# A change to a kernel

A Trainium2 kernel in raw Bass. Each change is traced through the code before it is run; then its result is given, and at the end why.

## The inputs

The reference program's inputs, by name, type and shape:

~~~text
x: float32 [6250, 32]
src: int32 [200000]
dst: int32 [200000]
edge_attr_3: float32 [200000, 3]
edge_attr_32: float32 [200000, 32]
L0_gnn_W: float32 [512, 32]
L0_gnn_b: float32 [32]
L1_gnn_w: float32 [4, 32, 32]
L1_gnn_fc_w: float32 [1, 64]
L1_gnn_fc_b: float32 [1]
L1_gnn_bias: float32 [32]
L2_gnn_W1a: float32 [32, 128]
L2_gnn_b1a: float32 [128]
L2_gnn_W2a: float32 [128, 32]
L2_gnn_b2a: float32 [32]
L2_gnn_W1b: float32 [32, 128]
L2_gnn_b1b: float32 [128]
L2_gnn_W2b: float32 [128, 32]
L2_gnn_b2b: float32 [32]
L3_gnn_lin0_w: float32 [32, 32]
L3_gnn_lin0_b: float32 [32]
L3_gnn_en1_w: float32 [128, 32]
L3_gnn_en1_b: float32 [128]
L3_gnn_en2_w: float32 [1024, 128]
L3_gnn_en2_b: float32 [1024]
L3_gnn_conv_bias: float32 [32]
L3_gnn_gru_wih: float32 [96, 32]
L3_gnn_gru_whh: float32 [96, 32]
L3_gnn_gru_bih: float32 [96]
L3_gnn_gru_bhh: float32 [96]
~~~

## The kernel

This version passes the check below. Parts that the changes do not touch are left out, as marked.

~~~python
import concourse.bass as bass
from concourse import mybir
from contextlib import ExitStack
F32 = mybir.dt.float32
I32 = mybir.dt.int32
ALU = mybir.AluOpType
ACT = mybir.ActivationFunctionType
AXX = mybir.AxisListType.X
P = 128
D = 32
ROW = 40
W_SRC, W_DST, W_SLO, W_DLO, W_A3, W_A32 = 0, 1, 2, 3, 4, 7
NY = 16
HEADS = 4
EH = 128
STEPS = 6
U = 4
Q = 4
class Kit:
    pass
class Steps:
    def __init__(self, engine, sem, base=0):
        self.engine, self.sem, self.base, self.n = engine, sem, base, 0
    def __call__(self, instruction):
        self.n += 1
        instruction.then_inc(self.sem, 1)
        self.engine.wait_ge(self.sem, self.base + self.n)
    def turn(self, i, each):
        return Steps(self.engine, self.sem, self.base + self.n + i * each)
# ... lines 30 to 34 left out
    k.NB = (k.N + P - 1) // P
    k.NP = k.NB * P
    k.LASTN = k.N - (k.NB - 1) * P
    k.G = 7
# ... lines 39 to 45 left out
    k.TURNS = k.NT // body
    k.BC = (k.NT + P - 1) // P
    return k
def semaphores(k, ctx, prefix=""):
# ... lines 50 to 56 left out
def spread(vector, parts=P):
    return vector.rearrange("(a f) -> a f", a=1).to_broadcast([parts, vector.shape[0]])
def column(vector):
    return vector.rearrange("(p a) -> p a", a=1)
def zero_psum(k, flat, banks, done):
    for b in range(banks):
        last = k.nc.tensor.matmul(flat[:, b * 512:(b + 1) * 512], k.zeros[:, 0:P], k.zeros[:, :],
                                  start=True, stop=True)
    last.then_inc(done, 1)
def layernorm_relu(k, step, x, h, big, small, squares_summed, scaled):
# ... lines 67 to 70 left out
    step(v.tensor_tensor(h[:, :, :], x[:, :, :], small[:, 0, :].unsqueeze(2).to_broadcast(wide), ALU.subtract))
    step(v.tensor_tensor(big[:, :, :], h[:, :, :], h[:, :, :], ALU.mult))
    step(v.tensor_reduce(small[:, 1, :], big[:, :, :], AXX, ALU.add))
    v.tensor_scalar(small[:, 1, :], small[:, 1, :], 1.0 / D, 1e-5, ALU.mult, ALU.add).then_inc(squares_summed, 1)
    step.engine.wait_ge(scaled, 1)
    step(v.reciprocal(small[:, 1, :], small[:, 1, :]))
    step(v.tensor_tensor(h[:, :, :], h[:, :, :], small[:, 1, :].unsqueeze(2).to_broadcast(wide), ALU.mult))
# ... lines 78 to 81 left out
def load_and_prepare(k, a):
    nc = k.nc
    with ExitStack() as ctx:
        sb = lambda n, s, d=F32: ctx.enter_context(nc.sbuf_tensor(n, s, d))
        sem = semaphores(k, ctx)
        en1_rows = sb("en1_rows", [EH, D])
        en2_rows = sb("en2_rows", [P, D * D // P, EH])
# ... lines 89 to 98 left out
        tp = ctx.enter_context(nc.psum_tensor("prep_tp", [P, 4, 512], F32))
# ... lines 100 to 105 left out
        def _(sp):
            def load(out, in_):
                sp.dma_start(out, in_).then_inc(loaded, 16)
                n_loads[0] += 1
            load(en1_rows[:, :], a["L3_gnn_en1_w"])
            load(en2_rows[:, :, :], rows_of(a["L3_gnn_en2_w"]))
            load(gru_rows[:, 0, :], a["L3_gnn_gru_wih"])
            load(gru_rows[:, 1, :], a["L3_gnn_gru_whh"])
            load(lin_rows[:, :], a["L3_gnn_lin0_w"])
            load(w0_rows[:, :, :], a["L0_gnn_W"].rearrange("(i j) o -> i j o", i=D))
            load(gru_b[:, 0, :], spread(a["L3_gnn_gru_bih"]))
            load(gru_b[:, 1, :], spread(a["L3_gnn_gru_bhh"]))
            load(fc[:, :], a["L1_gnn_fc_w"].to_broadcast([D, 2 * D]))
            load(w1_rows[:, :, :], a["L1_gnn_w"].rearrange("h f o -> f h o"))
            load(k.b0[:, :], spread(a["L0_gnn_b"]))
            load(k.w1[:, :], a["L1_gnn_w"].rearrange("h f o -> (h f) o"))
            load(k.fcb[:, :], spread(a["L1_gnn_fc_b"]))
            load(k.b1[:, :], spread(a["L1_gnn_bias"]))
            for n, s in enumerate("ab"):
                load(k.w2in[:, n, :], a[f"L2_gnn_W1{s}"])
                load(k.b2in[:, n:n + 1], column(a[f"L2_gnn_b1{s}"]))
                load(k.w2out[:, n, :], a[f"L2_gnn_W2{s}"])
# ... lines 128 to 134 stand in the diff
            load(k.X[0:k.LASTN, k.NB - 1, :], a["x"][(k.NB - 1) * P:k.N, :])
        @block.scalar
        def _(act):
            layernorm_root(k, act, small, squares_summed, scaled)
# ... lines 139 to 146 left out
        def _(pool):
# ... lines 148 to 150 left out
            step(nc.gpsimd.memset(k.zeros[:, :], 0.0))
            step = Steps(pool, consts)
            step(nc.gpsimd.iota(k.iota[:, :], [[1, P]], base=0, channel_multiplier=0,
                                allow_small_or_imprecise_dtypes=True))
            step(nc.gpsimd.memset(k.ident[:, :], 0.0))
            step(nc.gpsimd.memset(k.ones[:, :], 1.0))
            step(nc.gpsimd.affine_select(out=k.ident[:, :], in_=k.ident[:, :], compare_op=ALU.not_equal,
                                         fill=1.0, base=0, pattern=[[-1, P]], channel_multiplier=1))
            step(nc.gpsimd.affine_select(out=k.below[:, :], in_=k.ones[:, :], compare_op=ALU.is_gt,
                                         fill=0.0, base=0, pattern=[[1, P]], channel_multiplier=-1))
        @block.tensor
        def _(pe):
# ... lines 163 to 165 left out
            for c in range(8):
                flip(tp[:, c // 4, c % 4 * P:c % 4 * P + P], en2_rows[:, c, :], k.ident[:, :])
            flip(tp[0:D, 2, 0:EH], en1_rows[:, :], k.ident[:, :])
            for s in range(2):
                flip(tp[0:D, 2, P + s * 96:P + s * 96 + 96], gru_rows[:, s, :], k.ident[0:96, 0:96])
            flip(tp[0:D, 3, 0:D], lin_rows[:, :], k.ident[0:D, 0:D]).then_inc(turned, 1)
        @block.vector
        def _(dve):
# ... lines 174 to 176 left out
            v.memset(k.rgru[:, :], 0.0).then_inc(x_cleared, 1)
            dve.wait_ge(loaded, 16 * n_loads[0])
            step(v.tensor_copy(k.w0[:, :].rearrange("i (o j) -> i j o", j=NY), w0_rows[:, :, :]))
            for s in range(2):
                step(v.tensor_tensor(w1_fc[:, :, :], w1_rows[:, :, :],
                                     fc[:, s * D:s * D + D].unsqueeze(1).to_broadcast([D, HEADS, D]), ALU.mult))
                step(v.tensor_reduce(k.wa[:, s * HEADS:(s + 1) * HEADS], w1_fc[:, :, :], AXX, ALU.add))
            step(v.tensor_tensor(k.gate_b[:, 0:2 * D], gru_b[:, 0, 0:2 * D], gru_b[:, 1, 0:2 * D], ALU.add))
            step(v.tensor_copy(k.gate_b[:, 2 * D:4 * D].rearrange("p (s f) -> p s f", s=2), gru_b[:, :, 2 * D:3 * D]))
# ... lines 186 to 192 stand in the diff
            step(v.tensor_copy(k.rgru[D:2 * D, 3 * D:4 * D], tp[0:D, 2, P + 96 + 2 * D:P + 192]))
            step(v.tensor_copy(k.lin[:, :], tp[0:D, 3, 0:D]))
def place_edges(k, a):
    nc = k.nc
    T1 = k.TC + 1
    with ExitStack() as ctx:
        sb = lambda n, s, d=F32: ctx.enter_context(nc.sbuf_tensor(n, s, d))
        sem = semaphores(k, ctx)
# ... lines 201 to 209 left out
        last = sb("last", [P, 2, k.NB])
# ... lines 211 to 215 left out
        sums = ctx.enter_context(nc.psum_tensor("count_sums", [P, 2, 2, P], F32))
        loaded, cleared, counted, summed = sem("keys_in"), sem("keys_cleared"), sem("counted"), sem("summed")
# ... lines 218 to 220 left out
        def _(sp):
            sp.wait_ge(cleared, 1)
# ... lines 223 to 232 left out
        def _(pool):
            step = Steps(pool, numbered)
            step(nc.gpsimd.iota(tile_no[:, :], [[P, k.BC]], base=0, channel_multiplier=1,
                                allow_small_or_imprecise_dtypes=True))
        @block.tensor
        def _(pe):
            pe.wait_ge(counted, 1)
            for s in range(2):
                nc.tensor.matmul(sums[:, s, 0, 0:k.NB], k.ones[:, :], count[:, s, :], start=True, stop=True)
                done = nc.tensor.matmul(sums[:, s, 1, 0:k.NB], k.below[:, :], count[:, s, :], start=True, stop=True)
            done.then_inc(summed, 1)
        @block.vector
        def _(dve):
# ... lines 246 to 248 left out
            v.memset(keys[:, :, k.TC:T1], k.NB * P).then_inc(cleared, 1)
# ... lines 250 to 298 left out
def sort_edges(k, a):
# ... lines 300 to 303 left out
    with ExitStack() as ctx:
        sb = lambda n, s, d=F32: ctx.enter_context(nc.sbuf_tensor(n, s, d))
        sem = semaphores(k, ctx)
# ... lines 307 to 311 left out
        packed, free, put, cleared = sem("packed"), sem("rows_free"), sem("placed"), sem("rows_cleared")
# ... lines 313 to 318 left out
        def _(sp):
            sp.dma_start(attr3[:, 0:k.TC, :], a["edge_attr_3"][0:k.TC * P, :].rearrange("(p t) f -> p t f", p=P)).then_inc(loaded, 16)
            sp.dma_start(attr3[0:k.REM, k.TC, :], a["edge_attr_3"][k.TC * P:k.E, :]).then_inc(loaded, 16)
            sp.wait_ge(cleared, 2)
# ... lines 323 to 330 left out
        def _(dve):
            v = nc.vector
            for h in range(2):
                v.memset(rows[h][:, :, :], 0.0).then_inc(cleared, 1)
            dve.wait_ge(cleared, 2)
# ... lines 336 to 371 left out
def read_sorted(k):
    nc = k.nc
    C = k.NT // Q // Q
    with ExitStack() as ctx:
        sb = lambda n, s, d=F32: ctx.enter_context(nc.sbuf_tensor(n, s, d))
        sem = semaphores(k, ctx)
# ... lines 378 to 385 left out
        used, steps, made, stored = sem("sorted_used"), sem("read_steps"), sem("harm_made"), sem("harm_stored")
# ... lines 387 to 398 left out
        def _(act):
            with act.Fori(0, n // 2) as i:
                for h in range(2):
                    act.wait_ge(squared, 2 * i + h + 1)
                    nc.scalar.activation(t[:, :, 0], t[:, :, 0], ACT.Sqrt).then_inc(rooted, 1)
                    act.wait_ge(made, 2 * i + h + 1)
# ... lines 405 to 408 left out
        def _(dve):
# ... lines 410 to 414 left out
            with dve.Fori(0, n // 2) as i:
                for h in range(2):
# ... lines 417 to 463 left out
                    last.then_inc(made, 1)
                    dve.wait_ge(made, c + 1)
                    assert step.n == K
def project_nodes(k, name, src, rhs, width, sinks, sink, finish=None, store=None):
    nc, G = k.nc, k.G
    with ExitStack() as ctx:
        sb = lambda n, s, d=F32: ctx.enter_context(nc.sbuf_tensor(f"{name}_{n}", s, d))
        pb = lambda n, s: ctx.enter_context(nc.psum_tensor(f"{name}_{n}", s, F32))
        sem = semaphores(k, ctx, f"{name}_")
# ... lines 473 to 497 left out
        def _(act):
            act.sem_inc(multiplied, 1)
            with act.Fori(0, k.NG) as g:
                act.wait_ge(turned, g + 2)
                act.wait_ge(multiplied, g + 1)
                nc.scalar.activation(flat[:, :], turned_ps[:, 0:G * P], ACT.Copy).then_inc(flattened, 1)
# ... lines 504 to 525 left out
def harmonic_table(k):
    nc, G = k.nc, k.G
    with ExitStack() as ctx:
        sb = lambda n, s, d=F32: ctx.enter_context(nc.sbuf_tensor(n, s, d))
        sem = semaphores(k, ctx)
# ... lines 531 to 557 left out
        def _(act):
            with act.Fori(0, k.NG) as g:
                act.wait_ge(turned, g + 2)
                act.wait_ge(taken, g * G + 6)
                nc.scalar.activation(flat[:, :], turned_ps[:, 0:G * P], ACT.Copy).then_inc(flattened, 1)
# ... lines 563 to 577 left out
def gather(k, pool, s, c, q, free, copied, started, index, table, into, landed, before=0):
# ... lines 579 to 583 left out
    for u in range(U):
        g.indirect_dma_start(into[q][:, u, :], None, table,
                             bass.IndirectOffsetOnAxis(ap=index[q][:, u:u + 1], axis=0)).then_inc(landed[q], 16)
def one_hot_away(k, s, c, hot, near):
    for u in range(U):
        last = k.nc.scalar.activation(hot[:, u, :], k.iota[:, :], ACT.Abs, bias=k.neglo[s][:, bass.ds(c * U + u, 1)])
    last.then_inc(near, 1)
# ... lines 591 to 595 left out
def harmonic_layer(k):
    nc, s = k.nc, 1
    with ExitStack() as ctx:
        sb = lambda n, sh, d=F32: ctx.enter_context(nc.sbuf_tensor(n, sh, d))
        pb = lambda n, sh: ctx.enter_context(nc.psum_tensor(n, sh, F32))
        sem = semaphores(k, ctx)
        index = [sb(f"h_index{q}", [P, U], I32) for q in range(Q)]
        got = [sb(f"h_got{q}", [P, U, NY * D]) for q in range(Q)]
        harm = [sb(f"h_harm{q}", [P, U, NY]) for q in range(Q)]
        attr = [sb(f"h_attr{q}", [P, U, D]) for q in range(Q)]
        hot = [sb(f"h_hot{q}", [P, U, P]) for q in range(Q)]
        msg = [sb(f"h_msg{q}", [P, U, D]) for q in range(Q)]
# ... lines 608 to 611 left out
        sums = pb("h_sums", [P, 2048])
        turned_ps = [pb(f"h_turned_ps{h}", [D, U * P]) for h in range(2)]
        hidden_ps = [pb(f"h_hidden_ps{h}", [P, U * P]) for h in range(2)]
        free, copied, started = sem("h_free"), sem("h_copied"), sem("h_started")
        landed, base = k.landed, k.landed_base
        loaded = [sem(f"h_loaded{q}") for q in range(Q)]
        stored = [sem(f"h_stored{q}") for q in range(Q)]
        near, made, flipped, flat = sem("h_near"), sem("h_made"), sem("h_flipped"), sem("h_flat")
        hidden_done, hidden_made, multiplied, msg_made = sem("h_hid_done"), sem("h_hid_made"), sem("h_multiplied"), sem("h_msg_made")
# ... lines 621 to 637 left out
        def _(act):
            for q in range(Q):
                act.sem_inc(stored[q], 16)
            with act.Fori(0, k.TURNS) as i:
                for q in range(Q):
# ... lines 643 to 646 left out
                    nc.scalar.activation(turned[q % 2][:, :], turned_ps[q % 2][:, :], ACT.Copy).then_inc(flat, 1)
                    act.wait_ge(near, c + 1)
                    one_hot_of(k, hot[q]).then_inc(made, 1)
# ... lines 650 to 658 left out
        def _(pe):
            pe.sem_inc(free, Q)
            zero_psum(k, sums, 4, steps)
            with pe.Fori(0, k.TURNS) as i:
                for q in range(Q):
# ... lines 664 to 671 left out
                    pe.wait_ge(made, c + 1)
                    pe.wait_ge(msg_made, c + 3)
# ... lines 674 to 678 left out
        def _(dve):
            v = nc.vector
            dve.sem_inc(msg_made, 2)
            with dve.Fori(0, k.TURNS) as i:
                for q in range(Q):
                    c = i * Q + q
                    dve.wait_ge(msg_made, c + 1)
                    dve.wait_ge(landed[q], i * (16 * U) + (base + 16 * U))
# ... lines 687 to 693 left out
                    v.tensor_reduce(msg[q][:, :, :].rearrange("p u o -> p (u o)"),
                                    product[q % 2][:, :, :].rearrange("p u (o j) -> p (u o) j", j=NY), AXX, ALU.add).then_inc(msg_made, 1)
# ... lines 696 to 701 left out
def attention_tables(k):
    nc = k.nc
    with ExitStack() as ctx:
        sb = lambda n, s, d=F32: ctx.enter_context(nc.sbuf_tensor(n, s, d))
        sem = semaphores(k, ctx)
# ... lines 707 to 711 left out
        steps, ready, turned, reduced, spread_s, stored = (sem(f"at_{n}") for n in ("steps", "ready", "turned", "reduced", "spread", "stored"))
# ... lines 713 to 715 left out
        def _(dve):
# ... lines 717 to 721 left out
            v.tensor_reduce(least[:, 0:1], moved[:, :, :].rearrange("p b h -> p (b h)"), AXX, ALU.min).then_inc(ready, 1)
            dve.wait_ge(turned, 1)
            v.tensor_reduce(row[:, 0:1], ps[0:1, 0:P], AXX, ALU.min).then_inc(reduced, 1)
# ... lines 725 to 730 left out
        def _(pe):
            pe.wait_ge(ready, 1)
            nc.tensor.transpose(ps[0:1, 0:P], least[:, 0:1], k.ident[:, :]).then_inc(turned, 1)
# ... lines 734 to 741 left out
def attention_maxima(k):
    nc, s = k.nc, 0
    with ExitStack() as ctx:
        sb = lambda n, sh, d=F32: ctx.enter_context(nc.sbuf_tensor(n, sh, d))
        sem = semaphores(k, ctx)
        index = [sb(f"m_index{q}", [P, U], I32) for q in range(Q)]
        got = [sb(f"m_got{q}", [P, U, HEADS]) for q in range(Q)]
        hot = [sb(f"m_hot{q}", [P, U, P]) for q in range(Q)]
# ... lines 750 to 752 left out
        free, copied, started = sem("m_free"), sem("m_copied"), sem("m_started")
        landed, base = k.landed, k.landed_base
        near, made, diag_made, spread_s, taken, kept = (sem(f"m_{n}") for n in ("near", "made", "diag_made", "spread", "taken", "kept"))
# ... lines 756 to 762 left out
        def _(act):
            with act.Fori(0, k.TURNS) as i:
                for q in range(Q):
# ... lines 766 to 768 left out
                    act.wait_ge(near, c + 1)
                    one_hot_of(k, hot[q]).then_inc(made, 1)
        @block.tensor
        def _(pe):
            pe.sem_inc(free, Q)
            with pe.Fori(0, k.TURNS) as i:
                for q in range(Q):
                    c = i * Q + q
                    pe.wait_ge(made, c + 1)
# ... lines 778 to 784 left out
        def _(dve):
            v = nc.vector
            def keep(i, q):
                c, half = i * Q + q, q % 2
                dve.wait_ge(free, c + 1 + Q)
                v.tensor_reduce(best[half][:, :], spread_ps[half][:, :, :].rearrange("p u (h e) -> p (u h) e", h=HEADS),
                                AXX, ALU.max).then_inc(taken, 1)
# ... lines 792 to 797 left out
            def turn(i, first=False):
                for q in range(Q):
                    dve.wait_ge(landed[q], i * (16 * U) + (base + 16 * U))
                    wide = [P, U * HEADS, P]
                    v.tensor_tensor(diag[q % 2][:, :, :, :].rearrange("p u h e -> p (u h) e"),
                                    k.ident[:, :].unsqueeze(1).to_broadcast(wide),
                                    got[q][:, :, :].rearrange("p u h -> p (u h)").unsqueeze(2).to_broadcast(wide),
                                    ALU.mult).then_inc(diag_made, 1)
# ... lines 806 to 829 left out
def attention_layer(k):
    nc, s, W = k.nc, 0, HEADS * D + HEADS
    with ExitStack() as ctx:
        sb = lambda n, sh, d=F32: ctx.enter_context(nc.sbuf_tensor(n, sh, d))
        pb = lambda n, sh: ctx.enter_context(nc.psum_tensor(n, sh, F32))
        sem = semaphores(k, ctx)
        index = [sb(f"a_index{q}", [P, U], I32) for q in range(Q)]
        got = [sb(f"a_got{q}", [P, U, D + HEADS]) for q in range(Q)]
        hot = [sb(f"a_hot{q}", [P, U, P]) for q in range(Q)]
        cold = [sb(f"a_cold{h}", [P, U, P]) for h in range(2)]
        score = sb("a_score", [P, 2, U, HEADS])
        load = [sb(f"a_load{q}", [P, U, W]) for q in range(Q)]
        turned_ps = [pb(f"a_turned_ps{h}", [P, U * P]) for h in range(2)]
        own_ps = [pb(f"a_own_ps{h}", [P, 512]) for h in range(2)]
        sums = [pb(f"a_sums{h}", [P, U, 256]) for h in range(2)]
        free, copied, started = sem("a_free"), sem("a_copied"), sem("a_started")
        landed, base = k.landed, k.landed_base
        near, made, turned, flat, owned, steps, summed = (
            sem(f"a_{n}") for n in ("near", "made", "turned", "flat", "owned", "steps", "summed"))
        scored, powered, loaded, added = (sem(f"a_{n}") for n in ("scored", "powered", "loaded", "added"))
# ... lines 850 to 857 left out
        def _(act):
            def power(i, q):
                act.wait_ge(scored, i * Q + (q + 1))
                nc.scalar.activation(load[q % Q][:, :, HEADS * D:W], score[:, q % 2, :, :], ACT.Exp).then_inc(powered, 1)
            def turn(i, first=False):
                for q in range(Q):
# ... lines 864 to 866 left out
                    act.wait_ge(near, c + 1)
                    one_hot_of(k, hot[q]).then_inc(made, 1)
                    act.wait_ge(turned, c + 1)
                    nc.scalar.activation(cold[q % 2][:, :, :].rearrange("p u e -> p (u e)"), turned_ps[q % 2][:, :], ACT.Copy).then_inc(flat, 1)
# ... lines 871 to 877 left out
        def _(pe):
# ... lines 879 to 884 left out
            def turn(i, first=False):
                for q in range(Q):
                    c = i * Q + q
                    pe.wait_ge(made, c + 1)
# ... lines 889 to 906 left out
        def _(dve):
            v = nc.vector
            def rate(i, q):
                c = i * Q + q
                step = Steps(dve, steps, c * K)
                dve.wait_ge(landed[q], i * (16 * U) + (base + 16 * U))
# ... lines 913 to 952 left out
def attention_output(k):
    nc, G = k.nc, k.G
    with ExitStack() as ctx:
        sb = lambda n, s, d=F32: ctx.enter_context(nc.sbuf_tensor(n, s, d))
        sem = semaphores(k, ctx)
# ... lines 958 to 999 left out
        def _(act):
            with act.Fori(0, k.NG) as g:
                act.wait_ge(turned, g + 1)
                nc.scalar.activation(flat[:, :], turned_ps[:, 0:G * P], ACT.Copy).then_inc(flattened, 1)
            layernorm_root(k, act, small, squares_summed, scaled)
def node_networks(k):
    nc, G = k.nc, k.G
    half = G * P // 2
    with ExitStack() as ctx:
        sb = lambda n, s, d=F32: ctx.enter_context(nc.sbuf_tensor(n, s, d))
        sem = semaphores(k, ctx)
# ... lines 1011 to 1047 left out
        def _(act):
            with act.Fori(0, k.NG) as g:
                act.wait_ge(turned, g + 2)
                nc.scalar.activation(flat[:, :], turned_ps[:, 0:G * P], ACT.Copy).then_inc(flattened, 1)
# ... lines 1052 to 1057 left out
        def _(dve):
            with dve.Fori(0, k.NG) as g:
                dve.wait_ge(second_done, g + 1)
                for n, to in enumerate((k.first, second)):
                    nc.vector.tensor_tensor(to[:, bass.ds(g * G, G), :], outer_ps[:, n, 0:G * D].rearrange("p (j f) -> p j f", f=D),
                                            k.b2out[:, n, :].unsqueeze(1).to_broadcast([P, G, D]), ALU.add).then_inc(steps, 1)
# ... lines 1064 to 1068 left out
def gating_layer(k):
    nc, W = k.nc, 2 * D
    HALF = U // 2
    with ExitStack() as ctx:
        sb = lambda n, sh, d=F32: ctx.enter_context(nc.sbuf_tensor(n, sh, d))
        pb = lambda n, sh: ctx.enter_context(nc.psum_tensor(n, sh, F32))
        sem = semaphores(k, ctx)
        index = [sb(f"g_index{q}", [P, U], I32) for q in range(Q)]
        got = [sb(f"g_got{q}", [P, U, D]) for q in range(Q)]
        attr = [sb(f"g_attr{q}", [P, U, D]) for q in range(Q)]
        hot = [sb(f"g_hot{q}", [P, U, P]) for q in range(Q)]
        load = [sb(f"g_load{q}", [P, U, W]) for q in range(Q)]
        hidden = [sb(f"g_hidden{q}", [EH, HALF * P]) for q in range(Q)]
        weight = [sb(f"g_weight{q}", [P, HALF, D * D]) for q in range(Q)]
# ... lines 1083 to 1085 left out
        sums = [pb(f"g_sums{h}", [P, 512]) for h in range(2)]
        weight_ps = [pb(f"g_weight_ps{h}", [P, D * D]) for h in range(2)]
        free, copied, started = sem("g_free"), sem("g_copied"), sem("g_started")
        landed, base = k.landed, k.landed_base
# ... lines 1090 to 1092 left out
        near, made, squashed, gated_s, steps = (sem(f"g_{n}") for n in ("near", "made", "squashed", "gated_s", "steps"))
        summed, added, weighed, biased = (sem(f"g_{n}") for n in ("summed", "added", "weighed", "biased"))
        norms = [(sem(f"squares_summed{n}"), sem(f"scaled{n}")) for n in (3, 4)]
        chunks = k.TURNS * Q
        block = ctx.enter_context(nc.Block())
        @block.sync
        def _(sp):
            def put(s, i, q):
                sp.wait_ge(biased, (i * Q + q) * HALF + (s * chunks + 2) * HALF)
                sp.dma_start(k.weight_dram[q][:, bass.ds(i * (U * D * D) + s * (HALF * D * D), HALF * D * D)],
                             weight[q][:, :, :].rearrange("p u w -> p (u w)")).then_inc(stored[q], 16)
            for s in range(2):
                rows = k.edges[s].rearrange("(p t) w -> p t w", p=P)
                first = s * chunks
# ... lines 1107 to 1124 left out
        def _(pool):
            for s in range(2):
                with pool.Fori(0, k.TURNS) as i:
                    for q in range(Q):
                        gather(k, pool, s, i * Q + q, q, free, copied, started, index, k.second_table, got, landed, s * chunks)
        @block.scalar
        def _(act):
            for s in range(2):
                with act.Fori(0, k.TURNS) as i:
                    for q in range(Q):
                        c = i * Q + q
                        act.wait_ge(free, c + (s * chunks + 1))
                        one_hot_away(k, s, c, hot[q], near)
                        act.wait_ge(loaded[q], i * 16 + (s * k.TURNS + 1) * 16)
                        nc.scalar.activation(load[q][:, :, 0:D], attr[q][:, :, :], ACT.Sigmoid).then_inc(squashed, 1)
                        act.wait_ge(near, c + (s * chunks + 1))
                        one_hot_of(k, hot[q]).then_inc(made, 1)
# ... lines 1142 to 1144 left out
        def _(pe):
            pe.sem_inc(free, Q)
            for s in range(2):
                first = s * chunks
                with pe.Fori(0, k.TURNS) as i:
                    for q in range(Q):
                        c = i * Q + q
                        pe.wait_ge(fetched[q], i * 16 + (s * k.TURNS + 1) * 16)
                        for u in range(HALF):
# ... lines 1154 to 1160 stand in the diff
                        pe.wait_ge(added, c + (first + 1))
                        for u in range(U):
                            last = nc.tensor.matmul(sums[q % 2][:, u * W:(u + 1) * W], hot[q][:, u, :], load[q][:, u, :],
                                                    start=True, stop=True)
                        last.then_inc(free, 1)
        @block.vector
        def _(dve):
            v = nc.vector
            def add(s, i, q):
                c = i * Q + q
                step = Steps(dve, summed, (c + s * chunks) * U + 1)
                at = blocks_of(k, dve, s, c)
                dve.wait_ge(free, c + (s * chunks + 1 + Q))
                for u in range(U):
                    to = total[:, bass.ds(at[u], 1), :].rearrange("p a w -> p (a w)")
                    step(v.tensor_tensor(to, to, sums[q % 2][:, u * W:(u + 1) * W], ALU.add))
                dve.sem_inc(added, 1)
            dve.sem_inc(biased, HALF)
# ... lines 1179 to 1183 left out
            for s in range(2):
                def turn(i, opening=False):
                    for q in range(Q):
                        c = i * Q + q
# ... lines 1188 to 1194 stand in the diff
                        if q >= 1:
                            add(s, i, q - 1)
                        elif not opening:
                            add(s, i - 1, Q - 1)
# ... lines 1199 to 1205 left out
            step(v.tensor_tensor(quotient[:, :, :], quotient[:, :, :], total[:, :, D:W], ALU.mult))
# ... lines 1207 to 1212 left out
def edge_conditioned_layer(k, out):
    nc, s, G = k.nc, 1, k.G
    chunks = k.TURNS * Q
    W = 2 * D
    WIDE = D * D
    FOLD = 256
    V = U - 1
    with ExitStack() as ctx:
        sb = lambda n, sh, d=F32: ctx.enter_context(nc.sbuf_tensor(n, sh, d))
        sem = semaphores(k, ctx)
        index = [sb(f"e_index{h}", [P, 2 * U], I32) for h in range(2)]
        got = [sb(f"e_got{q}", [P, U, D]) for q in range(Q)]
        weight = [sb(f"e_weight{q}", [P, U, WIDE]) for q in range(Q)]
        hot = [sb(f"e_hot{q}", [P, U, P]) for q in range(Q)]
# ... lines 1227 to 1245 stand in the diff
        def _(sp):
            with sp.Fori(0, STEPS) as r:
                with sp.Fori(0, k.TURNS) as i:
                    for q in range(Q):
                        c = i * Q + q
                        sp.wait_ge(reached, r * chunks + c + 1)
                        sp.wait_ge(msg_made, r * chunks + c + 1)
                        sp.dma_start(weight[q][:, :, :].rearrange("p u w -> p (u w)"),
                                     k.weight_dram[q][:, bass.ds(i * (U * WIDE), U * WIDE)]).then_inc(loaded[q], 16)
            sp.wait_ge(cleared, 1)
# ... lines 1256 to 1259 left out
        def _(pool):
            g_ = nc.gpsimd
            def fill(h, t):
                g_.tensor_copy(index[h][:, :], k.other[s][:, bass.ds(t, 2 * U)]).then_inc(copied, 1)
            def turn(r, i, opening=False):
# ... lines 1265 to 1271 stand in the diff
                        at = q % 2 * U + u
                        g_.indirect_dma_start(got[q][:, u, :], None, k.round_table,
# ... lines 1274 to 1280 stand in the diff
                        pool.sem_inc(passed, 1)
                        fill(1, i * (Q * U) + 2 * U)
                    if q == 2:
                        for other in (0, 1):
                            pool.wait_ge(landed[other], done + 16 * U)
# ... lines 1286 to 1292 stand in the diff
                turn(r, 0, opening=True)
                with pool.Fori(1, k.TURNS) as i:
                    turn(r, i)
                pool.wait_ge(copied, (r + 1) * (2 * k.TURNS + 1))
        @block.scalar
# ... lines 1298 to 1303 stand in the diff
                        c = i * Q + q
                        act.wait_ge(free, r * chunks + c + 1)
# ... lines 1306 to 1315 stand in the diff
                    a_.activation(fresh[:, :, :], fresh[:, :, :], ACT.Tanh).then_inc(r_tanh, 1)
                act.wait_ge(r_steps, (r + 1) * (k.NG * RK) + 1)
                act.dma_start(rows_of(k.round_table), k.H[:, :, :]).then_inc(t_stored, 16)
        @block.tensor
        def _(pe):
            t_ = nc.tensor
            def gather_up(r, i, q):
                n = r * chunks + i * Q + q
                pe.wait_ge(made, n + 1)
                for u in range(V):
                    if u == 0:
# ... lines 1327 to 1341 stand in the diff
                                     start=False, stop=True, skip_group_check=True)
                last.then_inc(free, 1)
            def turn(r, i, opening=False):
# ... lines 1345 to 1348 left out
                    elif not opening:
                        add_up(r, i - 1, Q - 1)
            pe.sem_inc(free, Q)
# ... lines 1352 to 1358 stand in the diff
                add_up(r, k.TURNS - 1, Q - 1)
                with pe.Fori(0, k.NG) as g:
                    n = r * k.NG + g
# ... lines 1362 to 1403 stand in the diff
                    turn(r, i)
                fold(r, k.TURNS - 1, Q - 1)
                dve.wait_ge(free, (r + 1) * chunks + Q)
                dve.sem_inc(passed, 1)
                with dve.Fori(0, k.NG) as g:
# ... lines 1409 to 1412 left out
                    z = both[:, :, 0:D]
                    total = sums[:, bass.ds(g * (G * D), G * D)].rearrange("p (j f) -> p j f", f=D)
                    step(v.tensor_tensor(z, total, k.conv_b[:, :].unsqueeze(1).to_broadcast(wide), ALU.add))
# ... lines 1416 to 1422 stand in the diff
                    step(v.tensor_tensor(fresh[:, :, :], reset, gates[:, :, 3 * D:4 * D], ALU.mult))
                    step(v.tensor_tensor(fresh[:, :, :], fresh[:, :, :], gates[:, :, 2 * D:3 * D], ALU.add))
                    dve.sem_inc(r_fresh, 1)
                    dve.wait_ge(r_tanh, n + 1)
                    step(v.tensor_tensor(z, both[:, :, D:W], fresh[:, :, :], ALU.subtract))
                    step(v.tensor_tensor(z, z, update, ALU.mult))
                    step(v.tensor_tensor(k.H[:, at, :], z, fresh[:, :, :], ALU.add))
                    assert step.n == RK
            v.tensor_tensor(k.X[:, :, :], k.X[:, :, :], k.H[:, :, :], ALU.add).then_inc(cleared, 1)
def build(nc, a, out):
# ... lines 1433 to 1444 left out
    k.hid_dram = dram("edge_hidden", [EH, k.NT * P])
    with ExitStack() as ctx:
        sb = lambda n, s, d=F32: ctx.enter_context(nc.sbuf_tensor(n, s, d))
        k.X = sb("X", [P, k.NB, D])
        k.H = sb("H", [P, k.NB, D])
        k.iota, k.ident, k.ones, k.below = (sb(n, [P, P]) for n in ("iota", "ident", "ones", "below"))
        k.zeros = sb("zeros", [P, 512])
        k.w0, k.b0 = sb("w0", [D, NY * D]), sb("b0", [P, D])
        k.wa, k.w1, k.fcb, k.b1 = sb("wa", [D, 2 * HEADS]), sb("w1", [P, D]), sb("fcb", [P, 1]), sb("b1", [P, D])
# ... lines 1454 to 1460 stand in the diff
        k.landed_last = [ctx.enter_context(nc.semaphore(f"landed_last{q}")) for q in range(Q)]
        k.sent = [ctx.enter_context(nc.semaphore(f"sent{h}")) for h in range(2)]
        k.landed_base = 0
# ... lines 1464 to 1474 left out
        with ExitStack() as inner:
            k.scores, k.most, k.own, k.pooled = (
                inner.enter_context(nc.sbuf_tensor(n, [P, k.NB, w], F32))
# ... lines 1478 to 1490 left out
        def relu_of_sum(v, step, g, product):
            step(v.tensor_tensor(k.H[:, g, :], product, k.lin_b[:, :].unsqueeze(1).to_broadcast([P, k.G, D]), ALU.add))
# ... lines 1493 to 1506 left out
~~~

## The check

Each version is built for the chip and then run in the instruction-level simulator with its race detector on. The run must end, and the outputs must be finite and agree with the reference within bounds. A version can fail by a data race, a semaphore race, a deadlock, NaN or inf, wrong values, a read of memory that it has not written, or a refusal by the build. The simulator fills memory that was never written with NaN and refuses most reads of bytes that still belong to an earlier tile.

## Change 1, to the kernel above

~~~diff
--- before.py
+++ after.py
@@ -128,7 +128,7 @@
                 load(k.b2out[:, n, :], spread(a[f"L2_gnn_b2{s}"]))
             load(k.lin_b[:, :], spread(a["L3_gnn_lin0_b"]))
             load(k.en1_b[:, :], column(a["L3_gnn_en1_b"]))
-            load(k.en2_b[:, :], spread(a["L3_gnn_en2_b"]))
+            load(k.en2_b[:, 0, :], spread(a["L3_gnn_en2_b"]))
             load(k.conv_b[:, :], spread(a["L3_gnn_conv_bias"]))
             sp.wait_ge(x_cleared, 1)
             load(k.X[:, 0:k.NB - 1, :], rows_of(a["x"][0:(k.NB - 1) * P, :]))
@@ -186,7 +186,9 @@
             layernorm_relu(k, step, k.X, k.H, big, small, squares_summed, scaled)
             dve.wait_ge(turned, 1)
             for c in range(8):
-                step(v.tensor_copy(k.w2[:, c * P:(c + 1) * P], tp[:, c // 4, c % 4 * P:c % 4 * P + P]))
+                step(v.tensor_copy(k.w2[:, 0, c * P:(c + 1) * P], tp[:, c // 4, c % 4 * P:c % 4 * P + P]))
+            for w in (k.w2, k.en2_b):
+                step(v.tensor_copy(w[:, 1, :].rearrange("p (o i) -> p i o", i=D), w[:, 0, :].rearrange("p (i o) -> p i o", o=D)))
             step(v.tensor_copy(k.en1[:, :], tp[0:D, 2, 0:EH]))
             step(v.tensor_copy(k.rgru[0:D, 0:3 * D], tp[0:D, 2, P:P + 96]))
             step(v.tensor_copy(k.rgru[D:2 * D, 0:2 * D], tp[0:D, 2, P + 96:P + 96 + 2 * D]))
@@ -1154,7 +1156,7 @@
                             pe.wait_ge(biased, c * HALF + (first * HALF + u + 1))
                             for m in range(2):
                                 last = nc.tensor.matmul(weight_ps[u][:, m * 512:(m + 1) * 512], hidden[q][:, u * P:(u + 1) * P],
-                                                        k.w2[:, m * 512:(m + 1) * 512], start=True, stop=True)
+                                                        k.w2[:, s * u, m * 512:(m + 1) * 512], start=True, stop=True)
                             last.then_inc(weighed, 1)
                         pe.wait_ge(made, c + (first + 1))
                         pe.wait_ge(gated_s, c + (first + 1))
@@ -1188,7 +1190,7 @@
                         dve.wait_ge(stored[q], i * 16 + (s * k.TURNS + 1) * 16)
                         for u in range(HALF):
                             dve.wait_ge(weighed, c * HALF + (s * chunks * HALF + u + 1))
-                            v.tensor_tensor(weight[q][:, u, :], weight_ps[u][:, :], k.en2_b[:, :], ALU.add).then_inc(biased, 1)
+                            v.tensor_tensor(weight[q][:, u, :], weight_ps[u][:, :], k.en2_b[:, s * u, :], ALU.add).then_inc(biased, 1)
                         dve.wait_ge(landed[q], i * (16 * U) + (base + (s * k.TURNS + 1) * 16 * U))
                         dve.wait_ge(squashed, c + (s * chunks + 1))
                         v.tensor_tensor(load[q][:, :, D:W], load[q][:, :, 0:D], got[q][:, :, :], ALU.mult).then_inc(gated_s, 1)
@@ -1227,19 +1229,21 @@
         msg = [sb(f"e_msg{q}", [P, U, D]) for q in range(Q)]
         both, both_flat = sb("e_both", [P, G, W]), sb("e_both_flat", [W, G * P])
         gates, fresh = sb("e_gates", [P, G, 4 * D]), sb("e_fresh", [P, G, D])
-        node_ps = [ctx.enter_context(nc.psum_tensor(f"e_node{h}", [P, 1024], F32)) for h in range(2)]
+        node_ps, x_wide = (ctx.enter_context(nc.psum_tensor(f"e_{n}", [P, 1024], F32)) for n in ("node", "x_wide"))
         sums = ctx.enter_context(nc.psum_tensor("e_sums", [P, 2048], F32))
         landed, base = k.landed_last, 0
         loaded = [sem(f"e_loaded{q}") for q in range(Q)]
         copied, started = sem("e_copied"), sem("e_started")
-        near, made, scaled_a, scaled_b, msg_made, reached, folded, free = (
-            sem(f"e_{n}") for n in ("near", "made", "scaled_a", "scaled_b", "msg_made", "reached", "folded", "free"))
+        near, made, scaled_a, scaled_v, scaled_b, msg_made, reached, folded, free = (
+            sem(f"e_{n}") for n in ("near", "made", "scaled_a", "scaled_v", "scaled_b", "msg_made", "reached", "folded", "free"))
+        spread_x = sem("e_spread_x")
         t_stored = sem("et_stored")
         r_ready, r_turned, r_flat, r_done, r_gated, r_squashed, r_fresh, r_tanh, r_steps = (
             sem(f"er_{n}") for n in ("ready", "turned", "flat", "done", "gated", "squashed", "fresh", "tanh", "steps"))
         passed = sem("e_passed")
-        cleared, cleared_ps = sem("e_cleared"), sem("e_cleared_ps")
+        cleared = sem("e_cleared")
         RK = 7
+        x_ps = [x_wide[:, h * 512:h * 512 + U * D] for h in range(2)]
         block = ctx.enter_context(nc.Block())
         n_out = out.shape[0]
         @block.sync
@@ -1265,7 +1269,7 @@
                 for q in range(Q):
                     c = i * Q + q
                     done = (r * k.TURNS + i) * (16 * U)
-                    pool.wait_ge(scaled_b, r * chunks + c + 1)
+                    pool.wait_ge(spread_x, r * chunks + c + 1)
                     pool.wait_ge(copied, r * (2 * k.TURNS + 1) + i * 2 + (q // 2 + 1))
                     pool.sem_inc(started, 1)
                     for u in range(U):
@@ -1274,7 +1278,7 @@
                                               bass.IndirectOffsetOnAxis(ap=index[q // 2][:, at:at + 1], axis=0)).then_inc(landed[q], 16)
                     if q == 0:
                         if opening:
-                            pool.wait_ge(scaled_b, r * chunks + Q)
+                            pool.wait_ge(spread_x, r * chunks + Q)
                         else:
                             for other in (2, 3):
                                 pool.wait_ge(landed[other], done)
@@ -1286,7 +1290,7 @@
                         pool.sem_inc(passed, 1)
                         fill(0, i * (Q * U) + Q * U)
             with pool.Fori(0, STEPS) as r:
-                pool.wait_ge(scaled_b, r * chunks + Q)
+                pool.wait_ge(spread_x, r * chunks + Q)
                 pool.sem_inc(passed, 1)
                 fill(0, 0)
                 pool.wait_ge(t_stored, r * 16 + 16)
@@ -1298,6 +1302,7 @@
         def _(act):
             a_ = nc.scalar
             act.dma_start(rows_of(k.round_table), k.H[:, :, :]).then_inc(t_stored, 16)
+            act.sem_inc(spread_x, Q)
             with act.Fori(0, STEPS) as r:
                 with act.Fori(0, k.TURNS) as i:
                     for q in range(Q):
@@ -1306,10 +1311,13 @@
                         one_hot_away(k, s, c, hot[q], near)
                         act.wait_ge(near, r * chunks + c + 1)
                         one_hot_of(k, hot[q]).then_inc(made, 1)
+                        act.wait_ge(landed[q], (r * k.TURNS + i) * (16 * U) + (base + 16 * U))
+                        act.wait_ge(scaled_b, r * chunks + c + (Q - 1))
+                        a_.activation(x_ps[q % 2], got[q][:, :, :].rearrange("p u i -> p (u i)"), ACT.Copy).then_inc(spread_x, 1)
                 with act.Fori(0, k.NG) as g:
                     n = r * k.NG + g
                     act.wait_ge(r_turned, n + 1)
-                    a_.activation(both_flat[:, :], node_ps[0][0:W, 0:G * P], ACT.Copy).then_inc(r_flat, 1)
+                    a_.activation(both_flat[:, :], node_ps[0:W, 0:G * P], ACT.Copy).then_inc(r_flat, 1)
                     act.wait_ge(r_gated, n + 1)
                     a_.activation(gates[:, :, 0:2 * D], gates[:, :, 0:2 * D], ACT.Sigmoid).then_inc(r_squashed, 1)
                     act.wait_ge(r_fresh, n + 1)
@@ -1327,15 +1335,15 @@
                         pe.wait_ge(folded, n + 1)
                         pe.wait_ge(scaled_a, n + 1)
                     if u == 2:
-                        pe.wait_ge(scaled_b, n + (Q + 1))
+                        pe.wait_ge(scaled_v, n + 1)
                     for m in range(4):
-                        last = t_.matmul(node_ps[q % 2][:, u * FOLD:(u + 1) * FOLD], hot[q][:, u, :],
+                        last = t_.matmul(node_ps[:, u * FOLD:(u + 1) * FOLD], hot[q][:, u, :],
                                          weight[q][:, u, m * FOLD:(m + 1) * FOLD], start=m == 0, stop=m == 3)
                 last.then_inc(reached, 1)
             def add_up(r, i, q):
                 n = r * chunks + i * Q + q
                 at = blocks_of(k, pe, s, i * Q + q)
-                pe.wait_ge(folded, n + 3)
+                pe.wait_ge(folded, n + 2)
                 pe.wait_ge(msg_made, n + (Q + 1))
                 for u in range(U):
                     last = t_.matmul(sums[:, bass.ds(at[u] * D, D)], k.ident[:, :] if u < V else hot[q][:, u, :], msg[q][:, u, :],
@@ -1352,7 +1360,9 @@
             pe.sem_inc(reached, Q)
             with pe.Fori(0, STEPS) as r:
                 pe.wait_ge(r_steps, r * (k.NG * RK) + 1)
-                zero_psum(k, sums, 4, cleared_ps)
+                for b in range(0, k.NB * D, 512):
+                    e = min(b + 512, k.NB * D)
+                    t_.matmul(sums[:, b:e], k.zeros[:, 0:P], k.zeros[:, 0:e - b], start=True, stop=True)
                 turn(r, 0, opening=True)
                 with pe.Fori(1, k.TURNS) as i:
                     turn(r, i)
@@ -1362,42 +1372,45 @@
                     pe.wait_ge(r_ready, n + 1)
                     pe.sem_inc(passed, 1)
                     for j in range(G):
-                        last = t_.transpose(node_ps[0][0:W, j * P:(j + 1) * P], both[:, j, :], k.ident[:, :])
+                        last = t_.transpose(node_ps[0:W, j * P:(j + 1) * P], both[:, j, :], k.ident[:, :])
                     last.then_inc(r_turned, 1)
                     pe.wait_ge(r_flat, n + 1)
                     for j in range(G):
-                        last = t_.matmul(node_ps[1][:, j * P:(j + 1) * P], both_flat[:, j * P:(j + 1) * P], k.rgru[:, :], start=True, stop=True)
+                        last = t_.matmul(x_wide[:, j * P:(j + 1) * P], both_flat[:, j * P:(j + 1) * P], k.rgru[:, :], start=True, stop=True)
                     last.then_inc(r_done, 1)
         @block.vector
         def _(dve):
             v = nc.vector
             def scale(q, a, b, done):
                 w = weight[q][:, a:b, :].rearrange("p u (i o) -> p (u i) o", o=D)
-                x = got[q][:, a:b, :].rearrange("p u i -> p (u i)").unsqueeze(2).to_broadcast([P, (b - a) * D, D])
+                x = x_ps[q % 2][:, a * D:b * D].unsqueeze(2).to_broadcast([P, (b - a) * D, D])
                 v.tensor_tensor(w, w, x, ALU.mult).then_inc(done, 1)
             def fold(r, i, q):
                 n = r * chunks + i * Q + q
                 dve.wait_ge(reached, n + (Q + 1))
-                v.tensor_reduce(msg[q][:, 0:V, :], node_ps[q % 2][:, 0:V * FOLD].rearrange("p (u i o) -> p u o i", u=V, o=D),
+                v.tensor_reduce(msg[q][:, 0:V, :], node_ps[:, 0:V * FOLD].rearrange("p (u i o) -> p u o i", u=V, o=D),
                                 AXX, ALU.add).then_inc(folded, 1)
             def turn(r, i, opening=False):
                 for q in range(Q):
                     n = r * chunks + i * Q + q
                     dve.wait_ge(loaded[q], (r * k.TURNS + i) * 16 + 16)
-                    dve.wait_ge(landed[q], (r * k.TURNS + i) * (16 * U) + (base + 16 * U))
+                    dve.wait_ge(spread_x, n + (Q + 1))
                     scale(q, 0, 2, scaled_a)
-                    scale(q, 2, U, scaled_b)
                     if q >= 1:
                         fold(r, i, q - 1)
                     elif not opening:
                         fold(r, i - 1, Q - 1)
+                    scale(q, 2, V, scaled_v)
+                    w = weight[q][:, V, :].rearrange("p (o i) -> p o i", i=D)
+                    x = x_ps[q % 2][:, V * D:U * D].unsqueeze(1).to_broadcast([P, D, D])
+                    v.tensor_tensor(w, w, x, ALU.mult).then_inc(scaled_b, 1)
                     dve.wait_ge(scaled_b, n + (Q + 1))
                     dve.wait_ge(free, n + 1)
-                    v.tensor_reduce(msg[q][:, V, :], weight[q][:, V, :].rearrange("p (i o) -> p o i", o=D), AXX, ALU.add).then_inc(msg_made, 1)
+                    v.tensor_reduce(msg[q][:, V, :], weight[q][:, V, :].rearrange("p (o i) -> p o i", i=D), AXX, ALU.add).then_inc(msg_made, 1)
             dve.sem_inc(r_steps, 1)
             dve.sem_inc(scaled_b, Q)
             dve.sem_inc(msg_made, Q)
-            dve.sem_inc(folded, 2)
+            dve.sem_inc(folded, 1)
             with dve.Fori(0, STEPS) as r:
                 turn(r, 0, opening=True)
                 with dve.Fori(1, k.TURNS) as i:
@@ -1416,7 +1429,7 @@
                     step(v.tensor_scalar(z, z, 0.0, None, ALU.max))
                     v.tensor_copy(both[:, :, D:W], k.H[:, at, :]).then_inc(r_ready, 1)
                     dve.wait_ge(r_done, n + 1)
-                    v.tensor_tensor(gates[:, :, :], node_ps[1][:, 0:G * P].rearrange("p (j f) -> p j f", f=P),
+                    v.tensor_tensor(gates[:, :, :], x_wide[:, 0:G * P].rearrange("p (j f) -> p j f", f=P),
                                     k.gate_b[:, :].unsqueeze(1).to_broadcast([P, G, P]), ALU.add).then_inc(r_gated, 1)
                     dve.wait_ge(r_squashed, n + 1)
                     reset, update = gates[:, :, 0:D], gates[:, :, D:2 * D]
@@ -1454,7 +1467,7 @@
         k.w2in, k.b2in = sb("w2in", [D, 2, 128]), sb("b2in", [128, 2])
         k.w2out, k.b2out = sb("w2out", [128, 2, D]), sb("b2out", [P, 2, D])
         k.lin, k.lin_b, k.en1, k.en1_b = sb("lin", [D, D]), sb("lin_b", [P, D]), sb("en1", [D, EH]), sb("en1_b", [EH, 1])
-        k.w2, k.en2_b, k.conv_b = sb("w2", [EH, D * D]), sb("en2_b", [P, D * D]), sb("conv_b", [P, D])
+        k.w2, k.en2_b, k.conv_b = sb("w2", [EH, 2, D * D]), sb("en2_b", [P, 2, D * D]), sb("conv_b", [P, D])
         k.rgru, k.gate_b = sb("rgru", [2 * D, 4 * D]), sb("gate_b", [P, 4 * D])
         k.tile_block = sb("tile_block", [1, 2, U + k.BC * P], I32)
         k.landed = [ctx.enter_context(nc.semaphore(f"landed{q}")) for q in range(Q)]
~~~

### Trace

1. The hunks, in order.
- `en2_b` load goes to plane 0.
- `w2` copies go to plane 0; plane 1 of `w2` and `en2_b` is a permuted copy.
- Gating matmul and bias add take plane `s * u`.
- PSUM: `node_ps`, `x_wide` (1024 fp32 each), `sums`; new `scaled_v`, `spread_x`; `cleared_ps` gone; `x_ps[h]` inside `x_wide`.
- Three pool waits move from `scaled_b` to `spread_x`.
- ACT: `spread_x` preset Q; Copy of `got[q]` into `x_ps[q % 2]`; reads `node_ps`.
- PE: `scaled_v` wait, single `node_ps`, `folded` n+2, inline zeroing, gates into `x_wide`.
- DVE: `scale` reads `x_ps`, fold moved, slot V in (o i) layout, `folded` preset 1.
- `w2`, `en2_b` doubled.

2. Space and legality. PSUM is 2+2+4 = 8 banks, as before. SBUF grows by 2 × 4096 = 8 KiB per partition; several allocations are left out, so no total can be formed. The ACT write to PSUM is fp32, 128 columns. Each DVE multiply has one PSUM input, the most the Trainium skill ("PSUM — Partial Sum Buffer") permits. `s` and `u` are Python ints.

3. Layout. The copy gives plane1[o·32+i] = plane0[i·32+o]. The stepped copies into `w2[:, 0]` precede it; `en2_b` plane 0 is covered by `dve.wait_ge(loaded, 16 * n_loads[0])`. `put` stores pass s at offset `s * (HALF * D * D)`, so slot = 2s+u. `s * u` is 1 only for s=1, u=1: slot 3 = V. Slot V is read as `"p (o i) -> p o i"`, x broadcast with `unsqueeze(1)` over o, reduced over i. Slots 0 to 2 keep (i o). Writer and reader agree.

4. `spread_x`. Preset 4, one increment per chunk n. DVE waits n+5: copy n is done. Pool waits n+1: copy n−4, now the only reader of `got[q]`, has finished before the gather overwrites it. For n=0..3 the preset meets it. `r * chunks + Q` means every copy of earlier rounds is done, each behind its `landed` wait. ACT's `landed` value equals the one DVE dropped: 64 at r=i=0.

5. Can copy n overwrite `x_ps[q % 2]` under a reader? It waits `scaled_b >= n + 3`; preset 4, chunk m raises it to m+5, so m = n−2. That increment sits on the last reader of that half. The earlier readers, `scale(q, 0, 2)` and `scale(q, 2, V)`, are ahead in DVE's queue, which the PSUM page calls strict FIFO; this is queue order, with no semaphore of their own. Copy 0 needs 3, copy 1 needs 4, copy 2 needs 5. The halves start at columns 0 and 512, banks 0 and 1 of `x_wide`, so ACT writing one half while DVE reads the other is no collision.

6. Single `node_ps`. `gather_up` n waits `folded >= n + 1`; with preset 1 that is fold(n−1) complete, and n=0 passes on the preset. fold(n) waits `reached >= n + 5`, preset 4, gather_up n done. `add_up` waits n+2 = fold(n). The three groups, columns 0, 256, 512, run one after another, and `start` clears bits, not data. The pair alternates strictly.

7. Deadlock? DVE turn n: scale_a(n), fold(n−1), scaled_v(n), scaled_b(n), wait `free` n+1, msg_made(n). gather_up(n−1) needs scaled_a, scaled_v of n−1 and fold(n−2), all issued earlier. add_up(n−1) needs fold(n−1) and msg_made(n−1). The PE `turn` head is left out. Copy n needs scaled_b(n−2) and gather n, which needs copy n−4. At round end `fold(r, k.TURNS - 1, Q - 1)` serves the last add_up. Every wait points backwards.

8. `weight[q]` reload. SP waits `reached` n+1 (gather_up(n−4), behind scaled_a and scaled_v) and `msg_made` n+1 (slot V reduce, behind `scaled_b`). All three writers are covered.

9. Zeroing. `sums` readers finish before `pe.wait_ge(r_steps, r * 7 NG + 1)`. The range becomes `k.NB * D` columns. The reader takes G·D = 224 columns per g, up to NG·224. `k.H[:, at, :]` on a tile of NB blocks and `to[:, bass.ds(g * G, G), :]` point to NB = 7·NG; `k.NG` and `at` are left out. Each touched bank gets `start=True`, and the bits are set on the zeroed columns, so add_up accumulates on zero. The removed `cleared_ps` increment has no printed waiter; matmuls complete in program order by the Trainium skill ("TensorE: Matmul & The Clock Gate").

10. Node phase, `node_ps`. Transposes wait `r_ready`, which DVE raises after `free >= (r+1)·chunks + Q`; the last add_up waited on the last fold. The next transposes follow PE's own `r_flat` wait.

11. Node phase, `x_wide`. Gate matmuls write columns 0:896, both banks. They follow `r_ready`, behind DVE's own wait on the last `scaled_b`, so no `x_ps` reader remains. DVE reads after `r_done`. For g+1, `r_ready` comes after `r_squashed`, which followed `r_gated`.

12. Next round: does copy r·chunks overwrite gates still being read? Its `scaled_b` wait is already met. ACT, however, passed `act.wait_ge(r_gated, n + 1)` for the last g, and that increment is on the DVE read itself, which followed `r_done`. Both banks are released by that line. The gates are consumed before x lands, and x is rewritten before each use.

13. Neighbours on ACT. The copy follows `one_hot_of` on `hot[q]`, unrelated bytes. Two copies to the same half are linked by copy n−2 → `spread_x` → DVE → `scaled_b` → copy n. `act.sem_inc(spread_x, Q)` precedes all ACT increments, and all increments come from one engine, so each value has one meaning. On DVE, `scale(q, 2, V)` and the slot V multiply write disjoint slots; the reduce waits `scaled_b` n+5.

14. Semaphore `scaled_v`: no preset, chunk n gives n+1, PE waits n+1 before u=2. It matches.

15. Weighing. No fault certain on the printed lines was found. The possible ones, in order: SBUF overflow from 8 KiB more, with the edge layer already holding 64 KiB of `weight`; the queue-only order in step 5; NB against NG in step 9. The riskiest new access is the ACT write into `x_wide`, closed inside a round by `act.wait_ge(scaled_b, r * chunks + c + (Q - 1))` and across rounds by the `r_gated` wait. The forecast is a pass.

Verdict before the run: it passes the check (chance of passing: 66 in 100).

### Result

The version passed the check. It also gave the right result on a Trainium2 chip.

## Why change 1 passed

A near version failed with a data race:

~~~text
PsumBankConflict: PSUM bank conflict (core 0): Activation WRITE(e_sums) and the earlier PE WRITE(e_sums) both use PSUM bank 7, partitions 0-31, and nothing orders them: the earlier instruction is PE instruction #17157 and engine Activation is only synchronized with PE instructions through #17153.
Prior Instruction I-9327 :  PE Matmult out=[dt.float32@e_sums_set+1536:[[2048, 128], [1, 32]]] in=[dt.float32@zeros_set:[[512, 128], [1, 32]], dt.float32@zeros_set:[[512, 128], [1, 128]]] start_tensor_calc=True stop_tensor_calc=True tile_size=(128, 128) tile_position=(0, 0) 
[cut]
~~~

From that version to this one (the hunks that bear on the fault; 6 others are left out):

~~~diff
--- before.py
+++ after.py
@@ -1230,5 +1230,5 @@
         both, both_flat = sb("e_both", [P, G, W]), sb("e_both_flat", [W, G * P])
         gates, fresh = sb("e_gates", [P, G, 4 * D]), sb("e_fresh", [P, G, D])
-        node_ps = [ctx.enter_context(nc.psum_tensor(f"e_node{h}", [P, 1024], F32)) for h in range(2)]
+        node_ps, x_wide = (ctx.enter_context(nc.psum_tensor(f"e_{n}", [P, 1024], F32)) for n in ("node", "x_wide"))
         sums = ctx.enter_context(nc.psum_tensor("e_sums", [P, 2048], F32))
         landed, base = k.landed_last, 0
@@ -1244,5 +1244,5 @@
         cleared = sem("e_cleared")
         RK = 7
-        x_ps = [sums[:, 2048 - (2 - h) * (U * D):2048 - (1 - h) * (U * D)] for h in range(2)]
+        x_ps = [x_wide[:, h * 512:h * 512 + U * D] for h in range(2)]
         block = ctx.enter_context(nc.Block())
         n_out = out.shape[0]
@@ -1373,9 +1373,9 @@
                     pe.sem_inc(passed, 1)
                     for j in range(G):
-                        last = t_.transpose(node_ps[0][0:W, j * P:(j + 1) * P], both[:, j, :], k.ident[:, :])
+                        last = t_.transpose(node_ps[0:W, j * P:(j + 1) * P], both[:, j, :], k.ident[:, :])
                     last.then_inc(r_turned, 1)
                     pe.wait_ge(r_flat, n + 1)
                     for j in range(G):
-                        last = t_.matmul(node_ps[1][:, j * P:(j + 1) * P], both_flat[:, j * P:(j + 1) * P], k.rgru[:, :], start=True, stop=True)
+                        last = t_.matmul(x_wide[:, j * P:(j + 1) * P], both_flat[:, j * P:(j + 1) * P], k.rgru[:, :], start=True, stop=True)
                     last.then_inc(r_done, 1)
         @block.vector
@@ -1430,5 +1430,5 @@
                     v.tensor_copy(both[:, :, D:W], k.H[:, at, :]).then_inc(r_ready, 1)
                     dve.wait_ge(r_done, n + 1)
-                    v.tensor_tensor(gates[:, :, :], node_ps[1][:, 0:G * P].rearrange("p (j f) -> p j f", f=P),
+                    v.tensor_tensor(gates[:, :, :], x_wide[:, 0:G * P].rearrange("p (j f) -> p j f", f=P),
                                     k.gate_b[:, :].unsqueeze(1).to_broadcast([P, G, P]), ALU.add).then_inc(r_gated, 1)
                     dve.wait_ge(r_squashed, n + 1)
~~~

The riskiest line is the new ScalarE copy `a_.activation(x_ps[q % 2], got[q]..., ACT.Copy)`. The rule is from the Trainium skill ("PSUM — Partial Sum Buffer"): two engines must not touch the same bank and 32-partition quadrant at once, even at different columns. The message applies the same rule.

The near version put `x_ps` at `sums` columns 1792:1920 and 1920:2048. The last zeroing matmul, I-9327, writes 32 columns from offset 1536, so both lie in columns 1536:2048, bank 7 in the message. The Activation write is likely that copy; the message is cut before printing it. For the first copies of a round, ScalarE's waits on `free`, `landed[q]` and `scaled_b` do not depend on the zeroing, which increments no semaphore. The gap from #17153 to #17157 likely is the four zeroing matmuls.

The zeroing loop also stands in the passing version. There `x_ps = [x_wide[:, h * 512:h * 512 + U * D] ...]` gives each half its own bank outside `sums`, so no printed ScalarE line of this layer touches `sums`. TensorE writes `x_wide` only in the gate matmuls. They follow `r_ready` and `r_flat`, and the next round's copy follows `act.wait_ge(r_gated, n + 1)`. Another likely collision of the near version, the copy against VectorE reading the other half in bank 7, is not run.

The trace in hindsight. The forecast was right. Steps 5, 11 and 12 decided it: separate banks for the halves, and `r_ready` and `r_gated` fencing the gates. The trace never named `sums` and its unsignalled zeroing as the neighbour avoided.

Step 5 is false in "no semaphore of their own": `scale` increments `scaled_a` and `scaled_v`; ScalarE waits on neither.

Steps 2, 7 and 9 rested on left-out lines. The build settles the 8 KiB of SBUF. I-9327 ends at 1536 + 32 = 1568 columns, so `k.NB` is 49, a multiple of `G` = 7, as step 9 guessed. The queue order in step 5 passed the race detector, and the chip run gave the right result.

To carry over. When a change gives an engine a new PSUM write into spare columns, work out the bank of those columns and list every other engine's access to that bank, zeroing matmuls without an increment included. Disjoint columns do not separate them; another bank or a semaphore chain does.
